# A change to a kernel

A Trainium2 kernel in raw Bass. Each change is traced through the code before it is run; then its result is given, and at the end why.

## The inputs

From the reference program:

~~~python
kernel_name = 'mk_prb_d1_jaxref_r4_38b7f1'
~~~

The reference program's inputs, by name, type and shape:

~~~text
L0_attn_x: float32 [2, 2048, 256]
L0_attn_time_decay: float32 [256]
L0_attn_time_first: float32 [256]
L0_attn_key_w: float32 [256, 256]
L0_attn_value_w: float32 [256, 256]
L0_attn_recep_w: float32 [256, 256]
L0_attn_out_w: float32 [256, 256]
L0_ffn_gate_w: float32 [8, 256]
L0_ffn_gate_b: float32 [8]
L0_ffn_w1: float32 [8, 256, 256]
L0_ffn_b1: float32 [8, 256]
L0_ffn_w3: float32 [8, 256, 256]
L0_ffn_b3: float32 [8, 256]
L0_ffn_w2: float32 [8, 256, 256]
L0_ffn_b2: float32 [8, 256]
L0_ffn_ws1: float32 [512, 256]
L0_ffn_bs1: float32 [512]
L0_ffn_ws3: float32 [512, 256]
L0_ffn_bs3: float32 [512]
L0_ffn_ws2: float32 [256, 512]
L0_ffn_bs2: float32 [256]
~~~

## The kernel

This version passes the check below. Parts that the changes do not touch are left out, as marked.

~~~python
from contextlib import ExitStack
import concourse.bass as bass
from concourse import mybir
F32 = mybir.dt.float32
F32R = mybir.dt.float32r
BF16 = mybir.dt.bfloat16
I32 = mybir.dt.int32
ALU = mybir.AluOpType
ACT = mybir.ActivationFunctionType
AX_X = mybir.AxisListType.X
ds = bass.ds
P = 128
B, T, C = 2, 2048, 256
TOK = B * T
E, TOPK = 8, 2
FF, SF = 256, 512
KC = C // P
KS = SF // P
TIMES = 256
STEP = B * TIMES
NSTEP = T // TIMES
Q = STEP // P
NT = TOK // P
HALF = TIMES // P
# ... lines 25 to 29 left out
PIECE = 128
NPIECE = T // PIECE
# ... lines 32 to 47 left out
def at_least(eng, sem, value):
    if isinstance(value, int) and value <= 0:
        return
    eng.wait_ge(sem, value)
class Own:
    def __init__(self, eng, sem):
        self.eng, self.sem, self.n = eng, sem, 0
    def mark(self, ins):
        ins.then_inc(self.sem, 1)
        self.n += 1
    def wait(self):
        self.eng.wait_ge(self.sem, self.n)
    def link(self, ins):
        self.mark(ins)
        self.wait()
class OwnIn:
    def __init__(self, eng, sem, at, per, done=0):
        self.eng, self.sem, self.base, self.per, self.n = eng, sem, at.i * per + done, per, 0
    def mark(self, ins):
        ins.then_inc(self.sem, 1)
        self.n += 1
    def wait(self):
        self.eng.wait_ge(self.sem, self.base + self.n)
    def link(self, ins):
        self.mark(ins)
        self.wait()
    def close(self):
        assert self.n == self.per, (self.n, self.per)
# ... lines 76 to 82 stand in the diff
            return stack.enter_context(nc.sbuf_tensor(name, shape, dt))
        ident = sb("ident", [P, P], F32)
        slots = sb("slots", [P, TOPK, NT], I32)
        gates = sb("gates", [P, TOPK, NT], F32)
        tile_tok = sb("tile_tok", [P, TILES], I32)
        tile_exp = sb("tile_exp", [P, TILES], I32)
        raw_s13 = sb("raw_s13", [P, KC, 2 * SF], F32)
        raw_s2 = sb("raw_s2", [P, KS, C], F32)
        raw_o = sb("raw_o", [P, KC, C], F32)
        vr_hi, vr_lo = (sb(f"vr_{s}", [P, KC, 2 * C], F32R) for s in ("hi", "lo"))
        col0 = sb("col0", [P, KC, STEP], F32)
        col_hi0 = sb("col_hi0", [P, KC, STEP], F32R)
        col_lo0 = sb("col_lo0", [P, KC, STEP], F32R)
        vec_tf = sb("vec_tf", [P, KC], F32)
        vec_td = sb("vec_td", [P, KC], F32)
        vec_b1 = sb("vec_b1", [P, KS], F32)
        vec_b3 = sb("vec_b3", [P, KS], F32)
        row_b2 = sb("row_b2", [P, C], F32)
        y_stored = [kept.enter_context(nc.semaphore(f"y_stored{b}")) for b in range(2)]
        with ExitStack() as experts:
# ... lines 103 to 107 left out
            route(nc, x, first, decay, vec_tf, vec_td, gate_w, gate_b, w_all, b_all, xn_d, xT_d, ident, slots, gates,
                  tile_tok, tile_exp, w_hi, w_lo, bias_hl, ones2, raw_s13, raw_s2, raw_vr, col0)
            run_experts(nc, xn_d, y_d, y_stored, tab_d, vec_tf, vec_td, ident, tile_tok, tile_exp, w_hi, w_lo, bias_hl,
                        ones2,
                        [(raw_vr, vr_hi, vr_lo), (col0, col_hi0, col_lo0)],
                        [[(col0[:].rearrange("p k n -> p (k n)"), xT_d[:, 0, :]),
# ... lines 114 to 117 left out
                         [(raw_o[:], wo.rearrange("(k p) n -> p k n", p=P)),
                          (raw_s2[:], ws2.rearrange("(k p) n -> p k n", p=P)),
                          (row_b2[:], bs2.rearrange("(a n) -> a n", a=1).broadcast_to([P, C]))]])
        mix(nc, x, xT_d, y_d, y_stored, tab_d, out, slots, gates, vr_hi, vr_lo, raw_s13, raw_o, raw_s2,
            col0, col_hi0, col_lo0, vec_b1, vec_b3, row_b2)
def route(nc, x, first, decay, vec_tf, vec_td, gate_w, gate_b, w_all, b_all, xn_d, xT_d, ident, slots, gates,
          tile_tok, tile_exp, w_hi, w_lo, bias_hl, ones2, spare_x, spare_n0, spare_n1, spare_t):
    with ExitStack() as ctx:
        def sb(name, shape, dt):
            return ctx.enter_context(nc.sbuf_tensor(name, shape, dt))
        def bank(name, shape):
            return ctx.enter_context(nc.psum_tensor(name, shape, F32))
        def sem(name):
            return ctx.enter_context(nc.semaphore(name))
# ... lines 132 to 153 left out
        before = sb("before", [P, P], BF16)
# ... lines 155 to 229 left out
        xnv = xn_d.rearrange("(b i h p) c -> i p b h c", b=B, h=HALF, p=P)
# ... lines 231 to 234 left out
        with nc.Block() as block:
            @block.sync
            def _(sp):
                def load_x(a):
                    at_least(sp, s_xn, a.i - 1)
                    for b in range(B):
# ... lines 241 to 254 left out
                sp.dma_start(vec_td[:], decay).then_inc(s_small, 16)
                sp.dma_start(b_raw[:], b_all.rearrange("(p r) -> p r", p=P)).then_inc(s_small, 16)
                load_x(At(0, 1, 2))
                def step(a, more=True):
# ... lines 259 to 261 left out
                    for b in range(B):
# ... lines 263 to 289 left out
                bias = bias_hl[:].rearrange("h e n -> h (e n)").bitcast(F32)
                sp.dma_start(bias[0:1, :].rearrange("o (p r) -> o p r", p=P), b_hi[:].bitcast(F32)).then_inc(s_bias, 16)
                sp.dma_start(bias[1:2, :].rearrange("o (p r) -> o p r", p=P), b_lo[:].bitcast(F32)).then_inc(s_bias, 16)
                sp.wait_ge(s_bias, 32)
            @block.gpsimd
            def _(pool):
# ... lines 296 to 298 left out
                own.mark(nc.gpsimd.memset(ident[:], 0.0))
                own.wait()
# ... lines 301 to 305 left out
                nc.gpsimd.iota(base_i[:].rearrange("p (i b h) -> p i b h", b=B, h=HALF),
                               pattern=[[TIMES, NSTEP], [T, B], [P, HALF]], base=0,
# ... lines 308 to 320 left out
            def _(act):
# ... lines 322 to 324 left out
                def logit(a):
                    act.wait_ge(s_L, a.i + 1)
                    at_least(act, s_LT, a.i - 1)
                    nc.scalar.activation(gated[a.buf(2)][0:E, :], ps_G[a.buf(2)][:], ACT.Identity, bias=gb[:]
# ... lines 329 to 352 left out
                def exps(n, first_step, last_step):
                    t = slice(first_step * Q, last_step * Q)
                    act.wait_ge(s_shift, n + 1)
                    nc.scalar.activation(score[:, t], work[:, t], ACT.Exp).then_inc(s_exp, 1)
# ... lines 357 to 364 left out
                for n in range(PAIRS // BATCH):
# ... lines 366 to 370 left out
                    nc.scalar.activation(hot_tok[n % 2][:, 0], hot_tile[n % 2][:], ACT.Copy, scale=row[:]
# ... lines 372 to 434 left out
            def _(dve):
                dve.wait_ge(s_const, 6)
                nc.vector.tensor_copy(lane[:], lane_i[:])
                nc.vector.tensor_copy(lane_b[:], lane_i[:, :, None].broadcast_to([P, P, BATCH]))
# ... lines 439 to 448 left out
                def measure(a):
                    own = OwnIn(dve, s_stat, a, PER)
                    dve.wait_ge(s_xin[a.buf(2)], (a.uses(2) + 1) * 32)
                    for q in range(Q):
                        ins = nc.vector.bn_stats(stats[a.buf(2)][:, q, :], xin[a.buf(2)][:, q, :])
                    own.link(ins)
                    dve.sem_inc(s_go, 1)
                    for q in range(Q):
                        ins = nc.vector.bn_aggr(mv[a.buf(2)][:, q, :], stats[a.buf(2)][:, q, :])
                    own.link(ins)
                    own.close()
                    at_least(dve, s_std, a.i - 1)
                    nc.vector.tensor_scalar(var[a.buf(2)][:], mv[a.buf(2)][:, :, 1], EPS, None, ALU.add
                                            ).then_inc(s_var, 1)
                def norm(a):
                    own = OwnIn(dve, s_dve, a, 1)
                    dve.wait_ge(s_std, a.i + 1)
                    own.link(nc.vector.reciprocal(rstd[a.buf(2)][:], std[a.buf(2)][:]))
# ... lines 467 to 469 left out
                    for q in range(Q):
                        ins = nc.vector.tensor_scalar(xn[a.buf(2)][:, q, :], xin[a.buf(2)][:, q, :],
                                                      mv[a.buf(2)][:, q, 0:1], rstd[a.buf(2)][:, q:q + 1],
                                                      ALU.subtract, ALU.mult)
                    ins.then_inc(s_xn, 1)
# ... lines 475 to 506 left out
                def choose(n, first_step, last_step):
                    t = slice(first_step * Q, last_step * Q)
                    count = (last_step - first_step) * Q
                    def wide(ap):
                        return ap[:, :, None].broadcast_to([P, count, E])
                    dve.wait_ge(s_Lc, last_step)
                    own.link(nc.vector.tensor_reduce(red[:, t], logits[:, t], AX_X, ALU.max))
                    nc.vector.tensor_tensor(work[:, t], logits[:, t], wide(red[:, t]), ALU.subtract
                                            ).then_inc(s_shift, 1)
                    dve.wait_ge(s_exp, n + 1)
                    own.link(nc.vector.tensor_reduce(red[:, t], score[:, t], AX_X, ALU.add))
                    own.link(nc.vector.reciprocal(red2[:, t], red[:, t]))
                    own.link(nc.vector.tensor_tensor(score[:, t], score[:, t], wide(red2[:, t]), ALU.mult))
                    cur = score
                    for k in range(TOPK):
                        own.link(nc.vector.tensor_reduce(gates[:, k, t], cur[:, t], AX_X, ALU.max))
                        own.link(nc.vector.tensor_tensor(work2[:, t], cur[:, t], wide(gates[:, k, t]), ALU.is_equal))
                        own.link(nc.vector.tensor_tensor(work2[:, t], work2[:, t],
                                                         desc[:, None, :].broadcast_to([P, count, E]), ALU.mult))
                        own.link(nc.vector.tensor_reduce(red[:, t], work2[:, t], AX_X, ALU.max))
                        own.link(nc.vector.tensor_tensor(hot[k][:, t], work2[:, t], wide(red[:, t]), ALU.is_equal))
                        if k == 0:
                            own.link(nc.vector.scalar_tensor_tensor(out=work[:, t], in0=hot[0][:, t], scalar=-2.0,
                                                                    in1=score[:, t], op0=ALU.mult, op1=ALU.add))
                            cur = work
                    nc.vector.tensor_tensor(mask[:].rearrange("p e j -> p j e")[:, t], hot[0][:, t], hot[1][:, t],
                                            ALU.add).then_inc(s_mask, 1)
# ... lines 534 to 548 left out
                own.link(nc.vector.tensor_tensor_scan(out=filled[:].rearrange("p e j -> p (e j)"),
                                                      data0=keep[:].rearrange("p e j -> p (e j)"),
                                                      data1=ps_cnt[:, 1, :], initial=0.0,
                                                      op0=ALU.mult, op1=ALU.add))
                own.link(nc.vector.tensor_tensor(place[:], filled[:], total, ALU.subtract))
                own.link(nc.vector.tensor_tensor(place[:], place[:], prefix, ALU.add))
                own.link(nc.vector.tensor_scalar(ntile_i[:], filled[:, :, NT - 1], float(P - 1), None, ALU.add))
                own.link(nc.vector.tensor_scalar(ntile_i[:], ntile_i[:], 7, None, ALU.arith_shift_right))
                own.link(nc.vector.tensor_copy(ntile[:], ntile_i[:]))
                own.link(nc.vector.tensor_tensor_scan(out=last[:], data0=ones_f[:, 0:E], data1=ntile[:],
                                                      initial=0.0, op0=ALU.mult, op1=ALU.add))
                nc.vector.tensor_copy(last_b[:], last[:])
                own.link(nc.vector.tensor_tensor(start[:], last[:], ntile[:], ALU.subtract))
                own.link(nc.vector.scalar_tensor_tensor(out=place[:], in0=start[:, :, None].broadcast_to([P, E, NT]),
                                                        scalar=float(P), in1=place[:], op0=ALU.mult, op1=ALU.add))
                for k in range(TOPK):
                    own.link(nc.vector.tensor_tensor(work2[:], hot[k][:], place[:].rearrange("p e j -> p j e"),
                                                     ALU.mult))
                    own.link(nc.vector.tensor_reduce(slot_f[:, k * NT:(k + 1) * NT], work2[:], AX_X, ALU.add))
                own.link(nc.vector.tensor_scalar(slot_f[:], slot_f[:], 0.0, float(TILES * P - 1), ALU.max, ALU.min))
                own.link(nc.vector.tensor_copy(slots[:].rearrange("p k j -> p (k j)"), slot_f[:]))
                own.mark(nc.vector.tensor_scalar(part_i[:, 0, :], slots[:].rearrange("p k j -> p (k j)"), 7, None,
                                                 ALU.arith_shift_right))
                own.link(nc.vector.tensor_scalar(part_i[:, 1, :], slots[:].rearrange("p k j -> p (k j)"), P - 1, None,
                                                 ALU.bitwise_and))
                own.link(nc.vector.tensor_copy(part_b[:], part_i[:]))
                for n in range(PAIRS // BATCH):
                    sl = slice(n * BATCH, (n + 1) * BATCH)
# ... lines 577 to 579 left out
                    nc.vector.tensor_tensor(hot_tile[n % 2][:],
                                            part_b[:, 0, sl][:, None, :].broadcast_to([P, TILES, BATCH]),
                                            lane_b[:, 0:TILES, :], ALU.is_equal).then_inc(s_hott, 1)
                    if n == 3:
                        own.mark(nc.vector.tensor_tensor(
                            tile_no[:, :, 0:E - 1], lane_b[:, 0:TILES, 0:E - 1],
                            last_b[:, None, 0:E - 1].broadcast_to([P, TILES, E - 1]), ALU.is_ge))
                    if n == 4:
                        own.wait()
                        own.mark(nc.vector.tensor_reduce(exp_f[:], tile_no[:, :, 0:E - 1], AX_X, ALU.add))
                    if n == 5:
                        own.wait()
# ... lines 592 to 594 left out
                    nc.vector.tensor_tensor(hot_in[n % 2][:], part_b[:, 1, sl][:, None, :].broadcast_to([P, P, BATCH]),
# ... lines 596 to 598 left out
                    nc.vector.tensor_tensor(hot_tok[n % 2][:, 1], hot_tile[n % 2][:],
                                            base_b[:, tj:tj + BATCH][:, None, :].broadcast_to([P, TILES, BATCH]),
                                            ALU.mult).then_inc(s_hotd, 1)
# ... lines 602 to 604 left out
                own.link(nc.vector.tensor_copy(tok_f[:], ps_tok[:, 0, :]))
                own.link(nc.vector.tensor_tensor(tok_f[:], ps_tok[:, 1, :], tok_f[:], ALU.add))
                nc.vector.tensor_scalar(tile_tok[:], tok_f[:], 0.0, float(TOK - 1), ALU.max, ALU.min
                                        ).then_inc(s_tok, 1)
def run_experts(nc, xn_d, y_d, y_stored, tab_d, vec_tf, vec_td, ident, tile_tok, tile_exp, w_hi, w_lo, bias_hl, ones2,
                cuts, loads):
    with ExitStack() as ctx:
        def sb(name, shape, dt):
            return ctx.enter_context(nc.sbuf_tensor(name, shape, dt))
        def bank(name, shape):
            return ctx.enter_context(nc.psum_tensor(name, shape, F32))
        def sem(name):
            return ctx.enter_context(nc.semaphore(name))
        NG = 4
        picked = [sb(f"picked{b}", [P, 1], I32) for b in range(NG)]
        xg = [sb(f"xg{b}", [P, C], F32) for b in range(NG)]
        x_hi = [sb(f"x_hi{b}", [P, KC, P], F32R) for b in range(2)]
        x_lo = [sb(f"x_lo{b}", [P, KC, P], F32R) for b in range(2)]
        act1 = [sb(f"act1{b}", [P, FF], F32) for b in range(2)]
        hid = [sb(f"hid{b}", [P, FF], F32) for b in range(2)]
        h_hi = [sb(f"h_hi{b}", [P, KC, P], F32R) for b in range(2)]
        h_lo = [sb(f"h_lo{b}", [P, KC, P], F32R) for b in range(2)]
        y = [sb(f"y{b}", [P, C], F32) for b in range(2)]
        s_p = sb("s_p", [P, KC, PIECE + 1], F32)
        s_b = sb("s_b", [P, KC, PIECE + 1], F32)
# ... lines 630 to 637 stand in the diff
        ps_x = [bank(f"ps_x{b}", [P, KC, P]) for b in range(2)]
        ps_g = [bank(f"ps_g{b}", [P, 2 * FF]) for b in range(2)]
        ps_h = [bank(f"ps_h{b}", [P, KC, P]) for b in range(2)]
        ps_y = [bank(f"ps_y{b}", [P, C]) for b in range(2)]
        c_idx = sem("c_idx")
        c_go = sem("c_go")
        c_gath = [sem(f"c_gath{b}") for b in range(NG)]
        c_tx = sem("c_tx")
        c_xhi = sem("c_xhi")
        c_xlo = sem("c_xlo")
        c_g = sem("c_g")
        c_silu = sem("c_silu")
        c_h = sem("c_h")
        c_th = sem("c_th")
        c_hhi = sem("c_hhi")
        c_hlo = sem("c_hlo")
        c_y = sem("c_y")
        c_yc = sem("c_yc")
        c_ld = sem("c_ld")
# ... lines 657 to 662 stand in the diff
        t_sides = sem("t_sides")
        c_gate = sem("c_gate")
        t_exp = sem("t_exp")
        t_exp_f = sem("t_exp_f")
        t_bb = sem("t_bb")
        t_den = sem("t_den")
        t_rec = sem("t_rec")
        t_coef = sem("t_coef")
        t_est = sem("t_est")
        t_cst = sem("t_cst")
        with nc.Block() as block:
            @block.sync
            def _(sp):
                def store(a):
                    sp.wait_ge(c_yc, a.i + 1)
                    sp.dma_start(y_d[ds(a.i * P, P), :], y[a.buf(2)][:]).then_inc(y_stored[a.buf(2)], 16)
                def store_table(v, kinds, src, sem_):
                    sp.dma_start(tab_d[ds(v, 1), :, kinds].rearrange("o p n k t -> p (o n) (k t)"),
                                 src.rearrange("p n k t -> p n (k t)")).then_inc(sem_, 16)
                for r in range(4):
                    store(At(0, r, 4))
                    for dst, src in loads[r]:
                        sp.dma_start(dst, src).then_inc(c_ld, 16)
                with sp.Fori(1, ROUNDS - 1) as u:
# ... lines 687 to 698 stand in the diff
                sp.wait_ge(t_cst, NPIECE * 16)
            @block.gpsimd
            def _(pool):
                def gather(a):
                    at_least(pool, c_tx, a.i - NG + 1)
                    nc.gpsimd.tensor_copy(picked[a.buf(NG)][:], tile_tok[:, ds(a.i, 1)]).then_inc(c_idx, 1)
                    pool.wait_ge(c_idx, a.i + 1)
                    pool.sem_inc(c_go, 1)
                    pool.indirect_dma_start(
                        out=xg[a.buf(NG)][:], out_offset=None, in_=xn_d[:, :],
                        in_offset=bass.IndirectOffsetOnAxis(ap=picked[a.buf(NG)][:, 0:1], axis=0)
                    ).then_inc(c_gath[a.buf(NG)], 16)
                def denominator(u):
# ... lines 712 to 719 stand in the diff
                def factors(u):
# ... lines 721 to 727 stand in the diff
                    if not first:
                        factors(v - 2)
                    for r in range(1, count):
                        gather(At(v, r, 4))
                    denominator(v - 1)
                for r in range(8):
                    gather(At(r // 4, r % 4, 4))
                turn(2, first=True)
                turn(3)
                with pool.Fori(4, ROUNDS - 1) as v:
                    turn(v)
                turn(ROUNDS - 1, count=REST)
                factors(NPIECE)
                for n, (raw, hi, lo) in enumerate(cuts):
                    pool.wait_ge(c_whi, n + 1)
                    nc.gpsimd.tensor_tensor(lo[:], raw[:], hi[:].bitcast(F32), ALU.subtract).then_inc(c_wlo, 1)
            @block.tensor
            def _(pe):
# ... lines 746 to 766 left out
                def up(a, e):
                    pe.wait_ge(c_xlo, a.i + 1)
                    at_least(pe, c_h, a.i - 1)
                    three(ps_g[a.buf(2)][:], x_hi[a.buf(2)], x_lo[a.buf(2)], e, slice(0, 2 * FF)).then_inc(c_g, 1)
# ... lines 771 to 777 left out
                def down(a, e):
                    pe.wait_ge(c_hlo, a.i + 1)
                    at_least(pe, c_yc, a.i - 1)
                    three(ps_y[a.buf(2)][:], h_hi[a.buf(2)], h_lo[a.buf(2)], e, slice(2 * FF, WALL)).then_inc(c_y, 1)
# ... lines 782 to 814 left out
            def _(act):
# ... lines 816 to 819 left out
                def silu(a):
                    act.wait_ge(c_g, a.i + 1)
                    at_least(act, c_h, a.i - 1)
                    nc.scalar.activation(act1[a.buf(2)][:], ps_g[a.buf(2)][:, 0:FF], ACT.Tanh, scale=0.5
                                         ).then_inc(c_silu, 1)
                def cut_h(a):
                    act.wait_ge(c_th, a.i + 1)
                    at_least(act, c_y, a.i - 1)
                    nc.scalar.activation(h_hi[a.buf(2)][:], ps_h[a.buf(2)][:], ACT.Copy, scale=0.5).then_inc(c_hhi, 1)
                def result(a):
                    act.wait_ge(c_y, a.i + 1)
                    at_least(act, y_stored[a.buf(2)], a.uses(2) * 16)
                    nc.scalar.activation(y[a.buf(2)][:], ps_y[a.buf(2)][:], ACT.Copy).then_inc(c_yc, 1)
                def tile(a, first=False, left=3):
                    if left > 0:
                        silu(a.plus(1))
                    cut_h(a)
                    if left > 2:
                        cut_x(a.plus(3))
                    if not first:
                        result(a.plus(-1))
                cut_x(At(0, 0, 4))
                cut_x(At(0, 1, 4))
                silu(At(0, 0, 4))
                cut_x(At(0, 2, 4))
                def halves(u):
# ... lines 846 to 863 stand in the diff
                        if r == 0:
                            exps_decay(u)
                        if r == 1:
                            exps_first(u)
                        if r == 3:
                            halves(u)
                for r in range(4):
                    tile(At(0, r, 4), first=(r == 0))
                halves(0)
                turn(1)
                with act.Fori(2, ROUNDS - 1) as u:
                    turn(u)
                act.wait_ge(c_ld, sum(map(len, loads)) * 16)
                for r in range(REST):
                    for raw, hi, _ in cuts[r:r + 1]:
                        nc.scalar.activation(hi[:], raw[:], ACT.Copy).then_inc(c_whi, 1)
                    tile(At(ROUNDS - 1, r, 4), left=REST - 1 - r)
                result(At(ROUNDS - 1, REST - 1, 4))
            @block.vector
            def _(dve):
# ... lines 884 to 888 left out
                def gate(a):
                    dve.wait_ge(c_silu, a.i + 1)
                    nc.vector.scalar_tensor_tensor(out=act1[a.buf(2)][:], in0=act1[a.buf(2)][:], scalar=1.0,
                                                   in1=ps_g[a.buf(2)][:, 0:FF], op0=ALU.add, op1=ALU.mult
                                                   ).then_inc(c_gate, 1)
                def hidden(a):
                    dve.wait_ge(c_gate, a.i + 1)
                    at_least(dve, c_th, a.i - 1)
                    nc.vector.tensor_tensor(hid[a.buf(2)][:], ps_g[a.buf(2)][:, FF:2 * FF], act1[a.buf(2)][:],
                                            ALU.mult).then_inc(c_h, 1)
                def cut_h(a):
                    dve.wait_ge(c_hhi, a.i + 1)
                    at_least(dve, c_y, a.i - 1)
                    nc.vector.scalar_tensor_tensor(out=h_lo[a.buf(2)][:], in0=ps_h[a.buf(2)][:], scalar=0.5,
                                                   in1=h_hi[a.buf(2)][:].bitcast(F32), op0=ALU.mult,
# ... lines 904 to 912 left out
                def differences(u):
                    own = OwnIn(dve, t_own, At(u, 0, 1), 2)
                    if isinstance(u, int) and u == 0:
                        own.n += 1
                    else:
                        own.link(nc.vector.tensor_copy(s_p[:, :, 0:1], s_p[:, :, PIECE:PIECE + 1]))
                    for c in range(KC):
                        ins = nc.vector.tensor_tensor_scan(out=s_p[:, c, 1:PIECE + 1],
                                                           data0=grow[:, c:c + 1].broadcast_to([P, PIECE]),
                                                           data1=zero[:].broadcast_to([P, PIECE]),
                                                           initial=s_p[:, c, 0:1], op0=ALU.add, op1=ALU.add)
                    own.link(ins)
                    own.close()
                    at_least(dve, t_sides, u)
                    difference(0)
                    difference(1)
                def difference(i):
                    n, c = divmod(i, KC)
                    vec = (vec_tf, vec_td)[n]
                    ins = nc.vector.scalar_tensor_tensor(out=dif[:, n, c, :], in0=s_p[:, c, 0:PIECE],
                                                         scalar=vec[:, c:c + 1], in1=s_p[:, c, 0:PIECE],
                                                         op0=ALU.add, op1=ALU.subtract)
                    if i == 2 * KC - 1:
                        ins.then_inc(t_dif, 1)
                def scan_b(u):
                    dve.wait_ge(t_exp, u)
                    if not isinstance(u, int) or u > 1:
                        dve.wait_ge(t_den, u - 1)
# ... lines 941 to 948 stand in the diff
                    dve.wait_ge(t_den, u)
                    ins = nc.vector.reciprocal(rden[:, c, :], den[:, c, :])
                    if c == KC - 1:
                        ins.then_inc(t_rec, 1)
                def turn(u):
                    for r in range(4):
                        tile(At(u, r, 4))
                        if r == 0:
                            differences(u)
                        if r == 1:
                            scan_b(u)
                            difference(2)
                        if r == 2:
                            difference(3)
                            invert(u, 0)
# ... lines 964 to 973 stand in the diff
                gate(At(0, 0, 4))
                hidden(At(0, 0, 4))
                cut_x(At(0, 2, 4))
                for r in range(4):
                    tile(At(0, r, 4))
                    if r == 1:
                        differences(0)
                    if r == 2:
                        difference(2)
                        difference(3)
                turn(1)
                with dve.Fori(2, ROUNDS - 1) as u:
                    turn(u)
                for r in range(REST):
                    tile(At(ROUNDS - 1, r, 4), left=REST - 1 - r)
def mix(nc, x, xT_d, y_d, y_stored, tab_d, out, slots, gates, vr_hi, vr_lo, raw_s13, raw_o, raw_s2,
        col0, col_hi0, col_lo0, vec_b1, vec_b3, row_b2):
    with ExitStack() as ctx:
        def sb(name, shape, dt):
            return ctx.enter_context(nc.sbuf_tensor(name, shape, dt))
        def bank(name, shape):
            return ctx.enter_context(nc.psum_tensor(name, shape, F32))
        def sem(name):
            return ctx.enter_context(nc.semaphore(name))
        s13_hi, s13_lo = (sb(f"s13_{s}", [P, KC, 2 * SF], F32R) for s in ("hi", "lo"))
        o_hi, o_lo = (sb(f"o_{s}", [P, KC, C], F32R) for s in ("hi", "lo"))
        s2_hi, s2_lo = (sb(f"s2_{s}", [P, KS, C], F32R) for s in ("hi", "lo"))
        splits = ((raw_s13, s13_hi, s13_lo), (raw_o, o_hi, o_lo), (raw_s2, s2_hi, s2_lo))
        xT = [col0, sb("col1", [P, KC, STEP], F32)]
        x_hi = [col_hi0, sb("col_hi1", [P, KC, STEP], F32R)]
        x_lo = [col_lo0, sb("col_lo1", [P, KC, STEP], F32R)]
        res = [sb(f"res{b}", [P, Q, C], F32) for b in range(2)]
# ... lines 1006 to 1013 stand in the diff
        rw = sb("rw", [P, KC, B, TIMES], F32)
        a_hi = sb("a_hi", [P, KC, STEP], F32R)
        a_lo = sb("a_lo", [P, KC, STEP], F32R)
        act1 = [sb(f"sact{b}", [P, STEP], F32) for b in range(2)]
        hid = [sb(f"shid{b}", [P, STEP], F32) for b in range(2)]
        s_hi = sb("s_hi", [P, KS, STEP], F32R)
        s_lo = sb("s_lo", [P, KS, STEP], F32R)
        ps_v = bank("ps_v", [P, KC, STEP])
        ps_r = bank("ps_r", [P, KC, STEP])
        ps_w = [bank(f"ps_w{b}", [P, STEP]) for b in range(4)]
        b_xT = [sem(f"b_xT{b}") for b in range(2)]
        b_res = [sem(f"b_res{b}") for b in range(2)]
        b_ost = [sem(f"b_ost{b}") for b in range(2)]
        b_gath = [sem(f"b_gath{b}") for b in range(2)]
        b_idx = sem("b_idx")
        b_go = sem("b_go")
        b_whi = sem("b_whi")
        b_wlo = sem("b_wlo")
        b_xhi = sem("b_xhi")
        b_xlo = sem("b_xlo")
        b_xb = sem("b_xb")
        b_v = sem("b_v")
        b_r = sem("b_r")
        b_tanh = sem("b_tanh")
        b_rw = sem("b_rw")
        b_ahi = sem("b_ahi")
        b_alo = sem("b_alo")
        b_tab = [sem(f"b_tab{b}") for b in range(2)]
        b_z = sem("b_z")
        b_silu = sem("b_silu")
        b_h = sem("b_h")
        b_shi = sem("b_shi")
        b_slo = sem("b_slo")
        b_o = sem("b_o")
        b_fin = sem("b_fin")
        b_a = sem("b_a")
# ... lines 1050 to 1056 stand in the diff
            body(At(0, 1, 2), False, 2)
            with eng.Fori(1, NSTEP // 2 - 1) as u:
                body(At(u, 0, 2), False, 2)
                body(At(u, 1, 2), False, 2)
            body(At(NSTEP // 2 - 1, 0, 2), False, 1)
            body(At(NSTEP // 2 - 1, 1, 2), False, 0)
        with nc.Block() as block:
            @block.sync
            def _(sp):
                def load_cols(a):
                    at_least(sp, b_xhi, a.i - 2)
                    at_least(sp, b_xlo, a.i - 2)
                    sp.dma_start(xT[a.buf(2)][:].rearrange("p k n -> p (k n)"),
                                 xT_d[:, ds(a.i, 1), :].rearrange("p o n -> p (o n)")).then_inc(b_xT[a.buf(2)], 16)
                def load_rows(a):
                    at_least(sp, b_ost[a.buf(2)], a.uses(2) * 32)
                    for b in range(B):
                        sp.dma_start(res[a.buf(2)][:, b * HALF:(b + 1) * HALF, :],
                                     xv[ds(a.i, 1), :, b, :, :].rearrange("o p h c -> p (o h) c")
                                     ).then_inc(b_res[a.buf(2)], 16)
                def load_table(a):
                    at_least(sp, b_a, a.i * MIX - MIX)
                    for h in range(TIMES // PIECE):
                        sp.dma_start(
                            table[a.buf(2)][:, :, :, h * PIECE:(h + 1) * PIECE].rearrange("p n k t -> p (n k) t"),
                            tab_d[ds(a.i * (TIMES // PIECE) + h, 1)].rearrange("o p n k t -> p (o n k) t")
# ... lines 1083 to 1088 left out
                def step(a, first, left):
# ... lines 1090 to 1092 left out
                    for b in range(B):
# ... lines 1094 to 1102 left out
            def _(pool):
# ... lines 1104 to 1119 left out
                def bias(a):
                    pool.wait_ge(b_res[a.buf(2)], (a.uses(2) + 1) * 32)
                    nc.gpsimd.tensor_tensor(res[a.buf(2)][:], res[a.buf(2)][:],
                                            row_b2[:, None, :].broadcast_to([P, Q, C]), ALU.add).then_inc(b_xb, 1)
                def step(a, first, left):
                    bias(a)
# ... lines 1126 to 1133 left out
            def _(pe):
# ... lines 1135 to 1143 left out
                def values(a):
                    at_least(pe, b_xlo, a.i)
                    at_least(pe, b_a, a.i * MIX - MIX + 2)
# ... lines 1147 to 1162 left out
                def outputs(a, last=False):
                    def mixed(q):
                        for k in range(KC):
                            three_rows(ps_w[q][:, 0:C], a_hi, a_lo, k, slice(q * P, (q + 1) * P), o_hi, o_lo,
                                       k == 0, False)
                    def hidden(q, m):
                        return three_rows(ps_w[q][:, 0:C], s_hi, s_lo, m, slice(q * P, (q + 1) * P), s2_hi, s2_lo,
# ... lines 1170 to 1205 left out
            def _(act):
# ... lines 1207 to 1210 left out
                def receive(a):
                    act.wait_ge(b_r, a.i + 1)
                    at_least(act, b_rw, a.i)
                    nc.scalar.activation(th[:].rearrange("p k b t -> p k (b t)"), ps_r[:], ACT.Tanh, scale=0.5
# ... lines 1215 to 1220 left out
                def silu(a, m):
                    act.wait_ge(b_z, a.i * KS + m + 1)
                    at_least(act, b_h, a.i * KS + m - 1)
                    nc.scalar.activation(act1[m % 2][:], ps_w[m % 2 * 2][:], ACT.Silu, bias=vec_b1[:, m:m + 1]
# ... lines 1225 to 1229 left out
                def step(a, first, left):
# ... lines 1231 to 1233 left out
                    second = isinstance(a.i, int) and a.i == 1
# ... lines 1235 to 1239 left out
                        silu(a, 0)
                    silu(a, 1)
                    if first:
                        cut_a(a)
                    for m in range(KS):
                        cut_s(a, m)
                        if m + 2 < KS:
                            silu(a, m + 2)
                for raw, hi, _ in splits:
                    nc.scalar.activation(hi[:], raw[:], ACT.Copy).then_inc(b_whi, 1)
                steps(act, step)
            @block.vector
            def _(dve):
                def wide(ap):
                    return ap[:, :, None, :].broadcast_to([P, KC, B, TIMES])
                def time_mix(a, first, second):
                    own = OwnIn(dve, b_a, a, MIX)
                    tab = table[a.buf(2)]
# ... lines 1258 to 1270 stand in the diff
                        hidden(a, 0)
# ... lines 1272 to 1278 stand in the diff
                    own.mark(nc.vector.tensor_copy(sa[:, :, 0:1], sa[:, :, TIMES:TIMES + 1]))
                    own.link(nc.vector.tensor_tensor(part_a[:], part_a[:], part_v[:], ALU.add))
                    own.close()
                def receive(a):
                    dve.wait_ge(b_tanh, a.i + 1)
                    at_least(dve, b_ahi, a.i)
                    nc.vector.scalar_tensor_tensor(
                        out=rw[:].rearrange("p k b t -> p (k b t)"), in0=th[:].rearrange("p k b t -> p (k b t)"),
                        scalar=1.0, in1=part_a[:].rearrange("p k b t -> p (k b t)"), op0=ALU.add, op1=ALU.mult
                    ).then_inc(b_rw, 1)
                def experts(a, g):
                    buf, k = a.buf(2), g // 2
                    if g == 0:
                        dve.wait_ge(b_xb, a.i + 1)
                        dve.wait_ge(b_gath[buf], (a.uses(2) + 1) * 16 * TOPK * Q)
                    if g == 2:
                        dve.wait_ge(b_slot, a.i * TOPK + 1)
                    for q in (g % 2 * 2, g % 2 * 2 + 1):
                        ins = nc.vector.scalar_tensor_tensor(
                            out=res[buf][:, q, :], in0=yg[buf][:, k, q, :],
                            scalar=gates[:, k, ds(a.i * Q + q, 1)], in1=res[buf][:, q, :],
                            op0=ALU.mult, op1=ALU.add)
                    if g % 2:
                        ins.then_inc(b_slot, 1)
                def add_outputs(a, q0=0, q1=Q):
                    dve.wait_ge(b_slot, a.i * TOPK + TOPK)
                    for q in range(q0, q1):
                        dve.wait_ge(b_o, a.i * Q + q + 1)
                        nc.vector.tensor_tensor(res[a.buf(2)][:, q, :], ps_w[q][:, 0:C], res[a.buf(2)][:, q, :], ALU.add
# ... lines 1308 to 1312 left out
                def hidden(a, m):
# ... lines 1314 to 1316 left out
                    nc.vector.scalar_tensor_tensor(out=hid[m % 2][:], in0=ps_w[m % 2 * 2 + 1][:],
                                                   scalar=vec_b3[:, m:m + 1], in1=act1[m % 2][:],
                                                   op0=ALU.add, op1=ALU.mult).then_inc(b_h, 1)
# ... lines 1320 to 1323 left out
                def step(a, first, left):
                    second = isinstance(a.i, int) and a.i == 1
# ... lines 1326 to 1331 left out
                    elif second:
                        hidden(a, 0)
                    else:
                        add_outputs(a.plus(-1))
                    cut_a(a)
                    if not first:
                        if not second:
                            hidden(a, 0)
                        experts(a, 0)
                        hidden(a, 1)
                    for m in range(KS):
                        cut_s(a, m)
                        if m < 2:
                            if not first:
                                experts(a, m + 1)
                            hidden(a, m + 2)
                        if m == (1 if left > 0 else KS - 1) and not first:
                            experts(a, 3)
                    if first:
                        for g in range(1, TOPK * 2):
                            experts(a, g)
                nc.vector.memset(sa[:, :, 0:1], 0.0)
                for n, (raw, hi, lo) in enumerate(splits):
                    dve.wait_ge(b_whi, n + 1)
                    nc.vector.tensor_tensor(lo[:], raw[:], hi[:].bitcast(F32), ALU.subtract).then_inc(b_wlo, 1)
                steps(dve, step)
                add_outputs(LAST)
_OUT = (B, T, C)
def kernel(**inputs):
    import numpy as np
    import concourse.bacc as bacc
    from concourse.bass_utils import run_bass_kernel_spmd as run
    def get(name):
        return np.asarray(inputs[name])
    def cols(name):
        return np.swapaxes(get(name), -1, -2)
    def by_partition(a):
        a = a.reshape(-1, P, *a.shape[1:])
        return np.swapaxes(a, 0, 1)
    arrays = {
        "x": get("L0_attn_x"),
        "decay": by_partition(get("L0_attn_time_decay")),
        "first": by_partition(get("L0_attn_time_first")),
# ... lines 1375 to 1388 left out
    args = [nc.dram_tensor(k, v.shape, mybir.dt.from_np(v.dtype), kind="ExternalInput").ap()
            for k, v in arrays.items()]
    out = nc.dram_tensor("out", _OUT, F32, kind="ExternalOutput").ap()
# ... lines 1392 to 1394 left out
~~~

## The check

Each version is built for the chip and then run in the instruction-level simulator with its race detector on. The run must end, and the outputs must be finite and agree with the reference within bounds. A version can fail by a data race, a semaphore race, a deadlock, NaN or inf, wrong values, a read of memory that it has not written, or a refusal by the build. The simulator fills memory that was never written with NaN and refuses most reads of bytes that still belong to an earlier tile.

## Change 1, to the kernel above

~~~diff
--- before.py
+++ after.py
@@ -76,7 +76,7 @@
 def build(nc, x, decay, first, wvr, wo, gate_w, gate_b, w_all, b_all, ws13, bs1, bs3, ws2, bs2, out):
     xn_d = nc.dram_tensor("xn_rows", (TOK, C), F32, kind="Internal").ap()
     xT_d = nc.dram_tensor("xn_columns", (P, NSTEP, KC * STEP), F32, kind="Internal").ap()
-    tab_d = nc.dram_tensor("mix_tables", (T // PIECE, P, 4, KC, PIECE), F32, kind="Internal").ap()
+    tab_d = nc.dram_tensor("mix_tables", (T // PIECE, P, 3, KC, PIECE), F32, kind="Internal").ap()
     y_d = nc.dram_tensor("expert_rows", (TILES * P, C), F32, kind="Internal").ap()
     with ExitStack() as kept:
         def sb(name, shape, dt, stack=kept):
@@ -630,8 +630,11 @@
         grow = sb("grow", [P, KC], F32)
         zero = sb("zero", [P, 1], F32)
         dif = sb("dif", [P, 2, KC, PIECE], F32)
-        sides = sb("sides", [P, 2, 2, KC, PIECE], F32)
-        decays = sb("decays", [P, 2, 2, KC, PIECE], F32)
+        sides = sb("sides", [P, 3, KC, PIECE], F32)
+        decay = sb("decay_t", [P, KC, PIECE], F32)
+        firsts = sb("firsts", [P, 2, KC, PIECE], F32)
+        feed = sb("feed", [P, KC], F32)
+        one = sb("one", [P, 1], F32)
         den = sb("den", [P, KC, PIECE], F32)
         rden = sb("rden", [P, KC, PIECE], F32)
         coef = sb("coef", [P, 2, KC, PIECE], F32)
@@ -657,6 +660,7 @@
         c_whi = sem("c_whi")
         c_wlo = sem("c_wlo")
         t_own = sem("t_own")
+        t_feed = sem("t_feed")
         t_pool = sem("t_pool")
         t_dif = sem("t_dif")
         t_carry = sem("t_carry")
@@ -687,12 +691,12 @@
                     v = u - 1
                     store(At(u, 0, 4))
                     sp.wait_ge(t_exp, u)
-                    store_table(v, slice(0, 2), decays[:, 1], t_est)
+                    store_table(v, slice(0, 1), decay[:, None], t_est)
                     store(At(u, 1, 4))
                     store(At(u, 2, 4))
                     store(At(u, 3, 4))
                     sp.wait_ge(t_coef, u)
-                    store_table(v, slice(2, 4), coef[:], t_cst)
+                    store_table(v, slice(1, 3), coef[:], t_cst)
                 for r in range(REST):
                     store(At(ROUNDS - 1, r, 4))
                 sp.wait_ge(t_est, NPIECE * 16)
@@ -712,8 +716,8 @@
                     own = OwnIn(pool, t_pool, At(u - 1, 0, 1), 2)
                     pool.wait_ge(t_bb, u)
                     pool.wait_ge(t_exp_f, u)
-                    own.link(nc.gpsimd.tensor_tensor(den[:], decays[:, 0, 0], s_b[:, :, 0:PIECE], ALU.mult))
-                    own.link(nc.gpsimd.tensor_tensor(den[:], den[:], decays[:, 0, 1], ALU.add))
+                    own.link(nc.gpsimd.tensor_tensor(den[:], firsts[:, 0], s_b[:, :, 0:PIECE], ALU.mult))
+                    own.link(nc.gpsimd.tensor_tensor(den[:], den[:], firsts[:, 1], ALU.add))
                     own.close()
                     pool.sem_inc(c_go, 1)
                     nc.gpsimd.tensor_scalar(den[:], den[:], 1e-6, 2.0, ALU.add, ALU.mult).then_inc(t_den, 1)
@@ -721,7 +725,7 @@
                     pool.wait_ge(t_rec, u)
                     if not isinstance(u, int) or u > 1:
                         pool.wait_ge(t_cst, u * 16 - 16)
-                    nc.gpsimd.tensor_tensor(coef[:], decays[:, 0], rden[:, None].broadcast_to([P, 2, KC, PIECE]),
+                    nc.gpsimd.tensor_tensor(coef[:], firsts[:], rden[:, None].broadcast_to([P, 2, KC, PIECE]),
                                             ALU.mult).then_inc(t_coef, 1)
                 def turn(v, first=False, count=4):
                     gather(At(v, 0, 4))
@@ -846,18 +850,23 @@
                     act.wait_ge(t_dif, u + 1)
                     at_least(act, t_exp_f, u)
                     at_least(act, t_exp, u)
-                    nc.scalar.activation(sides[:, 0], dif[:], ACT.Relu)
-                    nc.scalar.activation(sides[:, 1], dif[:], ACT.Relu, scale=-1.0).then_inc(t_sides, 1)
+                    if isinstance(u, int) and u == 0:
+                        act.wait_ge(t_feed, 2)
+                    nc.scalar.activation(sides[:, 0:2], dif[:], ACT.Relu)
+                    nc.scalar.activation(sides[:, 2], dif[:, 0], ACT.Relu, scale=-1.0).then_inc(t_sides, 1)
                 def exps_decay(u):
                     act.wait_ge(t_sides, u)
                     if not isinstance(u, int) or u > 1:
                         act.wait_ge(t_est, u * 16 - 16)
                         act.wait_ge(t_bb, u - 1)
-                    nc.scalar.activation(decays[:, 1], sides[:, :, 1], ACT.Exp, scale=-1.0).then_inc(t_exp, 1)
+                    nc.scalar.activation(decay[:], sides[:, 1], ACT.Exp, scale=-1.0).then_inc(t_exp, 1)
                 def exps_first(u):
                     if not isinstance(u, int) or u > 1:
                         act.wait_ge(t_coef, u - 1)
-                    nc.scalar.activation(decays[:, 0], sides[:, :, 0], ACT.Exp, scale=-1.0).then_inc(t_exp_f, 1)
+                    for c in range(KC):
+                        nc.scalar.activation(firsts[:, 0, c, :], sides[:, 0, c, :], ACT.Exp, scale=-1.0,
+                                             bias=feed[:, c:c + 1])
+                    nc.scalar.activation(firsts[:, 1], sides[:, 2], ACT.Exp, scale=-1.0).then_inc(t_exp_f, 1)
                 def turn(u):
                     for r in range(4):
                         tile(At(u, r, 4))
@@ -941,8 +950,8 @@
                         nc.vector.tensor_copy(s_b[:, :, 0:1], s_b[:, :, PIECE:PIECE + 1]).then_inc(t_carry, 1)
                         dve.wait_ge(t_carry, u)
                     for c in range(KC):
-                        ins = nc.vector.tensor_tensor_scan(out=s_b[:, c, 1:PIECE + 1], data0=decays[:, 1, 0, c, :],
-                                                           data1=decays[:, 1, 1, c, :], initial=s_b[:, c, 0:1],
+                        ins = nc.vector.tensor_tensor_scan(out=s_b[:, c, 1:PIECE + 1], data0=decay[:, c, :],
+                                                           data1=one[:].broadcast_to([P, PIECE]), initial=s_b[:, c, 0:1],
                                                            op0=ALU.mult, op1=ALU.add)
                     ins.then_inc(t_bb, 1)
                 def invert(u, c):
@@ -964,10 +973,14 @@
                         if r == 3:
                             invert(u, 1)
                 nc.vector.memset(zero[:], 0.0)
+                nc.vector.memset(one[:], 1.0)
                 nc.vector.memset(s_b[:, :, 0:1], 0.0)
                 nc.vector.memset(s_p[:, :, 0:1], -10000.0)
                 nc.vector.tensor_scalar(grow[:], vec_td[:], 0.0, None, ALU.max).then_inc(t_own, 1)
                 dve.wait_ge(t_own, 1)
+                nc.vector.tensor_scalar(feed[:], vec_td[:], -10000.0, None, ALU.add).then_inc(t_feed, 1)
+                dve.wait_ge(t_feed, 1)
+                nc.vector.tensor_scalar(feed[:], feed[:], 10000.0, 0.0, ALU.add, ALU.min).then_inc(t_feed, 1)
                 nc.vector.sem_inc(t_carry, 1)
                 cut_x(At(0, 0, 4))
                 cut_x(At(0, 1, 4))
@@ -1006,8 +1019,7 @@
         yg = [sb(f"yg{b}", [P, TOPK, Q, C], F32) for b in range(2)]
         picked = [sb(f"rows{b}", [P, TOPK, Q], I32) for b in range(2)]
         sa = sb("sa", [P, KC * B, TIMES + 1], F32)
-        table = [sb(f"table{b}", [P, 4, KC, TIMES], F32) for b in range(2)]
-        fed = sb("fed", [P, KC, B, TIMES], F32)
+        table = [sb(f"table{b}", [P, 3, KC, TIMES], F32) for b in range(2)]
         part_a = sb("part_a", [P, KC, B, TIMES], F32)
         part_v = sb("part_v", [P, KC, B, TIMES], F32)
         th = sb("th", [P, KC, B, TIMES], F32)
@@ -1050,7 +1062,7 @@
         b_slot = sem("b_slot")
         xv = x.rearrange("b (i h p) c -> i p b h c", h=HALF, p=P)
         ov = out.rearrange("b (i h p) c -> i p b h c", h=HALF, p=P)
-        MIX = 6
+        MIX = 5
         LAST = At(NSTEP // 2 - 1, 1, 2)
         def steps(eng, body):
             body(At(0, 0, 2), True, 2)
@@ -1258,13 +1270,11 @@
                     v = ps_v[:].rearrange("p k (b t) -> p k b t", b=B)
                     dve.wait_ge(b_v, a.i + 1)
                     dve.wait_ge(b_tab[a.buf(2)], (a.uses(2) + 1) * 32)
-                    own.mark(nc.vector.tensor_tensor(fed[:], v, wide(tab[:, 1]), ALU.mult))
-                    own.mark(nc.vector.tensor_tensor(part_v[:], v, wide(tab[:, 3]), ALU.mult))
-                    own.wait()
+                    own.mark(nc.vector.tensor_tensor(part_v[:], v, wide(tab[:, 2]), ALU.mult))
                     for c in range(KC):
                         for b in range(B):
                             ins = nc.vector.tensor_tensor_scan(
-                                out=sa[:, c * B + b, 1:TIMES + 1], data0=tab[:, 0, c, :], data1=fed[:, c, b, :],
+                                out=sa[:, c * B + b, 1:TIMES + 1], data0=tab[:, 0, c, :], data1=v[:, c, b, :],
                                 initial=sa[:, c * B + b, 0:1], op0=ALU.mult, op1=ALU.add)
                     own.link(ins)
                     if first:
@@ -1272,7 +1282,7 @@
                     if second:
                         add_outputs(a.plus(-1), 0, 2)
                     own.link(nc.vector.tensor_tensor(
-                        part_a[:], sa[:, :, 0:TIMES].rearrange("p (k b) t -> p k b t", k=KC), wide(tab[:, 2]),
+                        part_a[:], sa[:, :, 0:TIMES].rearrange("p (k b) t -> p k b t", k=KC), wide(tab[:, 1]),
                         ALU.mult))
                     if second:
                         add_outputs(a.plus(-1), 2, Q)
~~~

### Trace

1. The hunks in order.
   - `tab_d`: kind axis 4 to 3.
   - Experts SBUF: `sides` becomes [P,3,KC,PIECE]; `decays` becomes `decay` plus `firsts`; `feed` and `one` are new.
   - Semaphore `t_feed` is new.
   - SP: table stores go to kinds 0:1 and 1:3.
   - Pool: `denominator` and `factors` read `firsts`.
   - ACT: `halves`, `exps_decay` and `exps_first` are rewritten, with bias `feed`.
   - DVE: `scan_b` adds `one`; the setup adds one memset and two `feed` instructions.
   - Mix: `table` has 3 kinds, `fed` is gone, MIX goes 6 to 5, `time_mix` loses the `fed` multiply and an `own.wait()`, and the scan reads `v` in PSUM.

2. Table shapes. `decay[:, None]` is [P,1,KC,128], giving [P,1,256]; the target with `slice(0, 1)` is also [P,1,256]. `coef` gives [P,2,256] against `slice(1, 3)`. Readers use 0 (decay), 1 and 2 (the coefs), so the kinds agree. Every piece stores all three kinds before the tail waits on `t_est` and `t_cst`.

3. Do the values survive? Before, s_b = s_b*exp(-relu(d)) + exp(-relu(-d)), with d = (s_p+td)-s_p.
   - td = -2: `grow` is 0 and `s_p` stays at -10000, so the additive factor is the constant exp(d). The new scan adds 1, and `feed` = min((td-10000)+10000, 0) = d moves that factor into `firsts[:, 0]`.
   - td = 1: d is not negative, the factor is 1 and `feed` is 0.

   The numerator scan is linear with the same constant factor, and kind 1 carries it. The first-branch term comes from `sides[:, 2]` and is unscaled. The values hold.

4. Is `sides` indexed rightly? `sides[:, 0:2]` takes relu of both kinds: 0 is tf, 1 is td. `exps_decay` reads 1; `exps_first` reads 0 and 2. Every slice is written, and `t_sides` rises on the last write. `halves(u)` waits for `t_exp_f` and `t_exp` at u before overwriting, and `t_exp_f` rises on the last of three ACT instructions. The Trainium skill calls the ScalarE queue strict FIFO. That closes it.

5. Reuse of `decay` and `firsts`. At u=2 `exps_decay` waits for `t_est` 16 and `t_bb` 1, which covers both the store and the scan of piece 0. `exps_first(2)` waits for `t_coef` 1, raised by the `factors` read that follows the denominator read on Pool. At u=1 neither buffer has a prior reader. Middle and last trips keep the same offsets.

6. Is `feed` ordered? DVE writes it (`t_feed` 1), waits for 1, rewrites it in place (2). ACT waits for 2 in `halves(0)`, before `turn(1)` reaches `exps_first(1)`. Only DVE increments `t_feed`, so each wait has one meaning. `one` is set before the `grow` instruction whose `t_own` increment DVE waits on; DVE is FIFO, so that wait covers it. The fp32 [P,1] bias and the step-0 `one` broadcast are legal operands.

7. Mix count. Marks are now `part_v` 1, scans 2, `part_a` 3, carry copy 4, final add 5, which matches `MIX = 5` and `close()`. `values(a)` still waits for `a.i * MIX - MIX + 2`. Is +2 still the end of the reads of `ps_v`? For a=1 it is 2: `part_v` and all four scans. For a=2 it is 7, the same point of step 1. For the last step, 7, it is 32, the same point of step 6. The scan has one SBUF stream and one PSUM stream, within VectorE's limit of one PSUM tensor input. No PSUM fault follows.

8. The removed `own.wait()`. It ordered `fed` before the scans, and `fed` no longer exists. What else did it order? The scan also reads `initial=sa[:, c * B + b, 0:1]`. For a=1 onward that column comes from the carry copy (mark 4), covered by the final `own.link`. For a=0 it comes from `nc.vector.memset(sa[:, :, 0:1], 0.0)`, which increments nothing. Formerly DVE waited for `b_a` 2 before the first scan; the multiplies raising it followed the memset in the FIFO, so that wait covered the memset.

9. Does any remaining wait cover it at a=0? After the memset DVE waits on:
   - `b_whi` 1 to 3, raised by ACT from splits that take nothing from this memset.
   - `b_tab[0]` 32, from SP; `load_table(0)` waits for a negative `b_a` value, hence for nothing.
   - `b_v` 1, from PE; `values(0)` waits for `b_xlo` 0 and a negative `b_a` value, both skipped; `col_hi0` and `col_lo0` were cut in the experts phase through `cuts`.

   `part_v` is marked but its value is not waited for before the scans. The first self-wait is the link after the scans, too late. PE lines 1135-1143 and 1147-1162 and DVE lines 1326-1331 are left out, so an indirect wait there (on `b_wlo`, say) cannot be excluded.

10. Can FIFO order alone carry this read-after-write? The Trainium skill says the VectorE drain does not make a same-engine read-after-write safe and that a semaphore is needed, though it measured one intervening operation removing the stale read. Here three splits and `part_v` intervene, so on the chip the zero would very likely be seen. The check asks for formal ordering, however, and the kernel guards even distant DVE pairs: `experts` waits on `b_slot` between g=0 and g=2. The memset and the first scan are left as an unordered write and read of `sa[:, :, 0:1]`.

11. Weighing. The algebra, indices, PSUM release and new semaphore hold. The exposed accesses are the initial columns of the first step's scans, whose only printed ordering was the deleted wait. The forecast is a data race in the first mix step, with the doubt resting on left-out waits of PE and DVE.

Verdict before the run: it fails with a data race (chance of passing: 36 in 100).

### Result

The version failed with a data race.

~~~text
RaceCondition: Single-core race (core 0)
READ(sa) without proper synchronization with prior op WRITE(sa) which is DVE instruction #708, but this READ is only synchronized with DVE instructions through #707.
Prior Instruction I-5597 : DVE Memset out=[dt.float32@sa_set:[[1028, 128], [257, 4]]] mode=Const constant=0 
Current Instruction I-5607 : DVE TensorScalarPtr out=[dt.float32@sa_set+1:[[1028, 128], [1, 256]]] in=[dt.float32@table0_set:[[1536, 128], [1, 256]], dt.float32@sa_set:[[1028, 128], [1, 1]], dt.float32@ps_v_set:[[1024, 128], [1, 256]]] op0=AluOpType.mult reverse0=False op1=AluOpType.add reverse1=False apply_transpose=False is_tensor_scalar_addr=False is_scalar_tensor_tensor=True is_tensor_tensor_scan=True negate_second_output=False 
~~~

## Trying a fix

Steps 8 to 10 found this fault. The write, DVE instruction #708 (I-5597), is the memset of `sa[:, :, 0:1]`; the read, I-5607, is the first `time_mix` scan, synchronized only through #707. A repair must make DVE wait once for something completed after the memset. `b_a` 1, raised by `part_v`, serves.

~~~diff
--- before.py
+++ after.py
@@ -1272,4 +1272,6 @@
                     dve.wait_ge(b_tab[a.buf(2)], (a.uses(2) + 1) * 32)
                     own.mark(nc.vector.tensor_tensor(part_v[:], v, wide(tab[:, 2]), ALU.mult))
+                    if first:
+                        own.wait()
                     for c in range(KC):
                         for b in range(B):
~~~

In the first step DVE now waits for `b_a` 1, which the `part_v` multiply raises behind the memset in the same FIFO, so the scans read an ordered column. Later steps take that column from the carry copy, covered by the final link. The wait adds no increment, so `MIX = 5` stands, and no space is used. The remaining risk is a second fault in the mix phase or in the values that the race hid; the trace's checks make it small. Chance of passing: 90 in 100.

The patched version passed the check.

The run confirms that one wait in the first step closes the race and that no second fault lay behind it in the check; the patched version was not run on a chip. It cures the fault, but holds the first scan for `part_v` too, which the scan does not read. "must make DVE wait once for something completed after the memset" is too narrow: an increment on `nc.vector.memset(sa[:, :, 0:1], 0.0)` itself, waited for before the scan, would also do.

## Why change 1 failed

The deciding rule is the one on the Trainium skill's VectorE page: program order on one engine does not make a read-after-write safe. Before the change, the wait for `b_a` 2 protected the first scan's `initial`, because both multiplies that raised it came after the memset. The page also measured that one intervening VectorE operation removes the stale read; here three splits and `part_v` intervene, so the chip would likely read the zero. That was not run.

The trace in hindsight. Steps 8 and 9 decided it: the removed wait had also covered the memset, and no printed wait replaced it. Step 9 left open an indirect wait in unprinted PE and DVE lines; the message settles that none covered the memset. The recounts of step 7 hold: five marks for `MIX = 5`, and PE thresholds 2, 7 and 32 for steps 1, 2 and 7. The `feed` algebra and the `ps_v` release, closed in steps 3 and 7, stand unchanged in the patched version, which passed the check.

To carry over. When a change deletes a self-wait along with the buffer it served, list every earlier write on that engine which the wait also covered, including setup memsets with no increment, and look for another wait before each first read, here the scan's `initial` column.
